# A change to a kernel

A Trainium2 kernel in raw Bass. Each change is traced through the code before it is run; then its result is given, and at the end why.

## The inputs

From the reference program:

~~~python
kernel_name = 'mk_gnn_ffn_d1_gnn_r8_d37eb0'
~~~

The reference program's inputs, by name, type and shape:

~~~text
x: float32 [6250, 256]
src: int32 [100000]
dst: int32 [100000]
L0_gnn_W1: float32 [512, 256]
L0_gnn_g1: float32 [512]
L0_gnn_b1: float32 [512]
L0_gnn_W2: float32 [256, 512]
L0_gnn_g2: float32 [256]
L0_gnn_b2: float32 [256]
L0_ffn_W1: float32 [256, 1024]
L0_ffn_b1: float32 [1024]
L0_ffn_Wg: float32 [1024, 8]
L0_ffn_bg: float32 [8]
L0_ffn_Wd: float32 [8, 1024, 256]
L0_ffn_bd: float32 [8, 256]
~~~

## The kernel

This version passes the check below. Parts that the changes do not touch are left out, as marked.

~~~python
from contextlib import ExitStack
import concourse.bass as bass
from concourse import mybir
F32, F16, I32, F32R = mybir.dt.float32, mybir.dt.float16, mybir.dt.int32, mybir.dt.float32r
I16, U8 = mybir.dt.int16, mybir.dt.uint8
ACT = mybir.ActivationFunctionType
ALU = mybir.AluOpType
AX = mybir.AxisListType
P = 128
N, C, IC, HID, NEXP, NE = 6250, 256, 512, 1024, 8, 100000
EPS = 1e-5
NT = -(-N // P)
NP_ = NT * P
LAST = N - (NT - 1) * P
KC, KI, KH = C // P, IC // P, HID // P
# ... lines 16 to 22 left out
ROLES = 3
SPAN = ((0, 2 * NT), (NT, 4 * NT), (3 * NT, 5 * NT))
# ... lines 25 to 30 left out
DENSE = (29, 30)
LAG = (3, 1)
NADJ = max(DENSE)
NG = NT - DENSE[0]
NBUILT = NT - NADJ
HALF = 64
WJ = -(-HALF // WIN)
WP = NADJ * P // HALF
WB = P // HALF * WJ
OHR = 4
TPG = 17
SLOTS = TPG * P
PARTS = (6, 6, 5)
PT = len(PARTS)
# ... lines 45 to 58 left out
assert N <= FAR and EROWS * EW == NE and EPAD >= NE + XT * P and SOME < EROWS < P
# ... lines 60 to 63 left out
W1ITEMS = KC * HID // 512
# ... lines 65 to 68 left out
def gnn_ffn_kernel(nc, x, src, dst, w1t, g1, b1, w2t, g2, b2, fw1, fb1, fwg, fbg, fwd, fbd, out, upto=99):
    with ExitStack() as ctx:
# ... lines 71 to 85 left out
        def at(name, off, shape, dt):
            return nc.alloc_sbuf_tensor_at(name, shape, dt, offset=base + off)
        R1, R2, R3, R4, R5 = 0, 52224, 102400, 152576, 177664
        END = 229368 - base
        m.at = at
        m.r1, m.r2, m.r3, m.r4, m.r5 = R1, R2, R3, R4, R5
        m.x = at("x_sb", R2, [P, NT, C], F32)
        m.table1 = at("table1", R1, [P, NT, 2 * C], F16)
        m.table2 = at("table2", R2, [P, NT, 2 * C], F16)
# ... lines 95 to 100 stand in the diff
        m.oh_x = at("oh_x", R3 + 54016, [P, XT, P], F16)
        m.wd_at, m.rows_at = R1, R1 + 4 * NEXP * KH * C
        m.ff_at = m.rows_at + 50976
        m.ring_at = m.ff_at + 36864
        assert m.ring_at + 24576 <= R5 + 2 * WJ * WP * 4
        m.rows = at("rows", m.rows_at, [P, NT, RW], F32)
        m.w1 = at("fw1_parts", m.ff_at, [P, W1ITEMS, 2, 512], F16)
# ... lines 108 to 116 left out
        m.id16 = small("id16", [P], F16)
        m.iota_r = small("iota_r", [P], F16)
        m.iota_k = small("iota_k", [KEYS], F16)
# ... lines 120 to 129 left out
        m.bn_g2 = small("bn_g2", [KC], F32)
        m.bn_b2 = small("bn_b2", [KC], F32)
# ... lines 132 to 141 left out
        spare = Place(m, R3 + 37632 + GR * BT * 4 * C)
# ... lines 143 to 146 left out
        assert spare.next <= R5
# ... lines 148 to 150 left out
        m.stats2 = m.at("stats2", R5 + take.next - R5 - KI * NSB * 24, [P, KC, NT, 6], F32)
        m.work = take.next
        m.ps = ctx.enter_context(nc.psum_tensor("ps", [P, 8, 512], F32))
# ... lines 154 to 156 left out
        m.xn_dram = nc.dram_tensor("xn_dram", [NP_, 2 * C], F16, kind="Internal").ap()
        m.w1_dram = nc.dram_tensor("w1_dram", [W1ITEMS, P, 2 * 512], F16, kind="Internal").ap()
        m.wd_dram = nc.dram_tensor("wd_dram", [WDITEMS, P, 2 * 512], F16, kind="Internal").ap()
        m.table_dram = nc.dram_tensor("table_dram", [NP_, 2 * C], F16, kind="Internal").ap()
        m.adj_dram = nc.dram_tensor("adj_dram", [NADJ, P, NT, P], F16, kind="Internal").ap()
# ... lines 162 to 169 left out
        m.agg = aggregate_tensors(m)
        m.w1_raw, m.s_w1raw = at("w1_raw", R3, [P, KC, IC], F32), m.middle_sem("d_raw")
# ... lines 172 to 186 left out
class Place:
    def __init__(self, m, start):
        self.m, self.next = m, start
    def __call__(self, name, shape, dt):
        size = mybir.dt.size(dt)
        for n in shape[1:]:
            size *= n
        t = self.m.at(name, self.next, shape, dt)
# ... lines 195 to 202 stand in the diff
    for _ in range(3):
        link(dve.tensor_tensor(t, y, y, ALU.mult))
        link(dve.scalar_tensor_tensor(t, t, -0.5, v, ALU.mult, ALU.mult))
        last = dve.scalar_tensor_tensor(y, t, 1.5, y, ALU.add, ALU.mult)
        link(last)
# ... lines 208 to 211 left out
def prepare(nc, m, a):
    SEG, SIGNS = 200, 8
    NS = EW // SEG
# ... lines 215 to 221 left out
    at = lambda name, off, shape, dt: m.at(name, off, shape, dt)
    dst_e, src_i = at("dst_e", m.r1, [P, SEG + EW], I32), at("src_i", m.r1 + 4000, [P, EW], I32)
    words = at("words", m.r1 + 7200, [P, EW], I32)
    d_hi, d_lo = at("d_hi", m.r1 + 10400, [P, NS, SEG], F16), at("d_lo", m.r1 + 12000, [P, NS, SEG], F16)
    low_i, delta = at("low_i", m.r3, [P, EW], I32), at("delta", m.r3 + 3200, [P, EW], F32)
    iota_s = at("iota_s", m.r3 + 6400, [P, MOST], F16)
    above = at("above", m.r3 + 8960, [P, 2, NS, MOST], F16)
    signs = at("signs", m.r3 + 29440, [P, SIGNS, SEG], F16)
    oh_l, oh_h = at("oh_l", m.r3 + 32640, [P, NS, P], F16), at("oh_h", m.r3 + 33664, [P, NS, NT], F16)
    below = at("below", m.r3 + 34080, [P, NS, NT], F16)
    assert NS * SEG == EW and MOST * 2 <= 8960 - 6400 and 8960 + 4 * NS * MOST <= 29440
# ... lines 233 to 237 left out
    assert take.next <= m.r3 + 37632 + GR * BT * 4 * C
    take = Place(m, m.r1 + 31232)
    slot_c, slot_s, chunk_t = (take(n, [P, WJ, WP], F16) for n in ("slot_c", "slot_s", "chunk_t"))
    third, digit, valid = (take(n, [P, WJ, WP], F16) for n in ("third", "digit", "valid"))
    rounded, bits = take("rounded", [P, WJ, WP], F32), take("bits", [P, WJ, WP], F32)
    in_group, odd, oddf = take("in_group", [P, WJ, 2], F16), take("odd", [WP, 1], I32), take("oddf", [WP, 1], F32)
    assert take.next <= m.r2
# ... lines 245 to 247 left out
    tri, ones16, hist = take("tri", [P, P], F16), take("ones16", [P, P], F16), take("hist", [P, NT], F16)
    step, lastrow = take("step", [P, P], F32), take("lastrow", [1, P], F32)
    head_i, head_f = take("head_i", [P, 2, NS], I32), take("head_f", [P, 2, NS], F32)
    head, head_q = take("head", [P, NS], F32), take("head_q", [P, len(SEARCH), NS], F32)
    sel, firstm = take("sel", [P, WJ], F32), take("firstm", [P, NADJ + 1, 2], F32)
# ... lines 253 to 263 left out
    assert take.next <= m.work + 8192
    S = m.short_sem
    s_xd, s_distp, s_disrow = S("a_xd"), S("a_distp"), S("a_disrow")
    disrow = m.at("disrow", m.r1 + 50176, [NT, P], F32)
    s_pad, s_dst, s_src, s_words, s_rows, s_kept = (S("a_" + n) for n in ("pad", "dst", "src", "words", "rows", "kept"))
# ... lines 269 to 290 left out
    assert len(STORES) == 7 and NT % GT == 0
    def sync(sp):
        rows = lambda of, p0, p1: of[p0 * EW:p1 * EW].rearrange("(p n) -> p n", n=EW)
        before = lambda p0, p1: bass.AP(a.dst.tensor, p0 * EW - SEG, [[EW, p1 - p0], [1, SEG]])
        sp.dma_start(dst_e[0:FULL, SEG:], rows(a.dst, 0, FULL)).then_inc(s_dst, 16)
        sp.dma_start(dst_e[1:81, 0:SEG], before(1, 81)).then_inc(s_dst, 16)
        sp.wait_ge(s_pad, 2)
        for p0, p1 in ((FULL, SOME), (SOME, EROWS)):
            sp.dma_start(dst_e[p0:p1, SEG:], rows(a.dst, p0, p1)).then_inc(s_dst, 16)
        for p0, p1 in ((81, SOME + 1), (SOME + 1, EROWS)):
            sp.dma_start(dst_e[p0:p1, 0:SEG], before(p0, p1)).then_inc(s_dst, 16)
# ... lines 302 to 315 left out
        sp.dma_start(m.dst_pad.rearrange("(p n) -> p n", n=EW), dst_e[:, SEG:]).then_inc(s_kept, 16)
        sp.dma_start(m.src_pad.rearrange("(p n) -> p n", n=EW), src_i[:, :]).then_inc(s_kept, 16)
# ... lines 318 to 322 left out
        sp.dma_start(m.dis_dram.rearrange("(t p) -> t p", p=P), disrow[:, :]).then_inc(m.agg.s_dis, 16)
# ... lines 324 to 327 left out
        sp.wait_ge(s_kept, 32)
    def scalar(act):
        act.wait_ge(s_nodeh, 1)
        n = 0
        for t0, t1 in SEARCH:
            for t in range(t0, t1):
# ... lines 334 to 336 left out
                act.activation(signs[:, n % SIGNS, :], m.ps[:, NEAR[n % 4], 0:SEG], ACT.Sign, bias=nodeh[:, t:t + 1], scale=-1.0,
# ... lines 338 to 348 left out
        act.wait_ge(s_kept, 32)
        act.wait_ge(s_rows, 16)
        for g, (t0, t1) in enumerate(STORES):
# ... lines 352 to 373 left out
    def gpsimd(pool):
# ... lines 375 to 383 left out
        pool.tensor_copy(half_words[:, :, 1], dst_e[:, SEG:]).then_inc(s_words, 1)
        for mat in (sel, m.id32, m.id16, step, lastrow):
# ... lines 386 to 403 left out
        pool.affine_select(out=step[:, :], in_=step[:, :], compare_op=ALU.not_equal, fill=-1.0,
# ... lines 405 to 412 left out
        pool.affine_select(out=step[:, :], in_=step[:, :], compare_op=ALU.not_equal, fill=1.0,
# ... lines 414 to 430 left out
    def tensor(pe):
        def search(q):
            t0, t1 = SEARCH[q]
            pe.wait_ge(s_above, q + 1)
            for t in range(t0, t1):
# ... lines 436 to 438 left out
                for k in range(NS):
                    rows = above[:, q % 2, k, (t - t0) * P:(t - t0 + 1) * P]
                    pe.matmul(m.ps[:, NEAR[n % 4], 0:SEG], rows, d_hi[:, k, :], start=k == 0, stop=False)
                    last = pe.matmul(m.ps[:, NEAR[n % 4], 0:SEG], rows, d_lo[:, k, :], start=False, stop=k == NS - 1)
# ... lines 443 to 466 left out
        pe.matmul(m.ps[:, 3, 0:NT], step[:, :], first[:, 0:NT], start=True, stop=False)
# ... lines 468 to 505 left out
    def vector(dve):
        link = chain_on(m, dve)
        dve.memset(dst_e[FULL:P, :], FAR).then_inc(s_pad, 1)
        dve.memset(dst_e[0:1, 0:SEG], 0).then_inc(s_pad, 1)
        dve.memset(src_i[FULL:P, :], 0).then_inc(s_pad, 1)
        dve.memset(m.x[:, NT - 1, :], 0.0).then_inc(s_xtail, 1)
        dve.memset(m.agg.oh_r[96:P, :, :, :], 1.0)
        dve.memset(m.agg.oh_k[96:P, :, :, NT:], BASEONE)
        dve.memset(m.agg.oh_k[96:P, :, 0, 0:NT], BASEONE)
        dve.memset(m.agg.oh_k[96:P, :, 1:, 0:NT], 0.0)
# ... lines 516 to 521 left out
        heads = dst_e[:, SEG:].rearrange("p (k n) -> p k n", n=SEG)[:, :, 0]
        link(dve.tensor_copy(head[:, :], heads))
        link(dve.memset(head[0:1, 0:1], -1.0))
        for q, (t0, t1) in enumerate(SEARCH):
            dve.tensor_scalar(head_q[:, q, :], head[:, :], -float(t0 * P), None, ALU.add)
        link(dve.tensor_tensor(delta[:, :], dst_e[:, SEG:], dst_e[:, 0:EW], ALU.subtract))
# ... lines 528 to 573 left out
        link(dve.tensor_scalar(rowf[:, :], rowf[:, :], float(SEG), float(SEG // 2), ALU.mult, ALU.add))
# ... lines 575 to 599 left out
        dve.sem_inc(s_first, 1)
# ... lines 601 to 609 left out
        dve.sem_inc(s_scale, 1)
# ... lines 611 to 613 left out
        dve.sem_inc(s_shift, 1)
# ... lines 615 to 624 left out
        dve.tensor_scalar(over[:NG, 1:2], b8f[:, :], float(SLOTS), None, ALU.is_gt).then_inc(s_over, 1)
        dve.sem_inc(s_col, 1)
# ... lines 627 to 639 left out
        for i in range(len(STORES) + 1):
# ... lines 641 to 644 left out
            if i == KEYS_AT:
                dve.wait_ge(s_keys, 2)
                dve.tensor_scalar(valid[:, :, :], slot_c[:, :, :], -2.25, 2.25, ALU.max, ALU.min)
                link(dve.tensor_tensor(by_half(slot_s), by_half(slot_c), in_group[:, :, :].unsqueeze(2).to_broadcast([P, WJ, NADJ, 2]), ALU.add))
# ... lines 649 to 656 left out
                dve.sem_inc(s_keyed, 1)
            if i == LISTS:
# ... lines 659 to 662 left out
                dve.sem_inc(s_lsp, 1)
# ... lines 664 to 670 left out
            if i == WEIGHTS - 1:
                scales[5](dve)
                scales[3](dve)
                dve.sem_inc(scales[4], 1)
            if i > 0:
                low(i - 1)
        for piece in range(NPIECE):
            self_loops(dve, m, 0, piece)
# ... lines 679 to 683 left out
def store_table(sp, m, table, t0, t1, s_out):
    sp.dma_start(m.table_dram[t0 * P:t1 * P, :].rearrange("(t p) c -> p t c", p=P), table[:, t0:t1, :]).then_inc(s_out, 16)
class Plan:
    def __init__(self, second):
        self.nd = DENSE[second]
        self.ng = NT - self.nd
        self.dense = range(self.ng, NT)
        self.nbat = self.ng * PT
        self.blk0, self.gb0 = second * DENSE[0], second * NG
        self.bat0 = PT * self.gb0
        self.lag = LAG[second]
    def batches(self, i):
        k, n = i - self.lag, self.nd - self.lag
# ... lines 697 to 699 left out
def built_order():
    order, at, extra = [], [], list(range(NBUILT, NG))
    for i in range(DENSE[0]):
# ... lines 703 to 706 left out
    return order + extra, at
ORDER, PLACE = built_order()
def groups_of(step):
    if step < 0:
        return range(0)
# ... lines 712 to 721 stand in the diff
assert all(groups_of(i).stop <= GPB * (PLACE[i] + 3) for i in range(DENSE[0]))
def window(w):
    half, j = divmod(w, WJ)
    return half, j, min(WIN, P - WIN * w)
def at_spot(groups, g):
    return [groups[SPOTS.index(g)]] if g in SPOTS and SPOTS.index(g) < len(groups) else []
def aggregate_tensors(m):
    a = Names()
    take = Place(m, m.work)
    m.oh_g = take("oh_g", [P, GOR, BT, P], F16)
# ... lines 732 to 734 left out
    a.oh_r, a.oh_k = take("oh_r", [P, OHR, ROLES, P], F16), take("oh_k", [P, OHR, ROLES, 3 * NT], F16)
    take = Place(m, m.r5 + PARTR * 2048)
    a.idl = take("x_idl", [P, P], F16)
# ... lines 738 to 741 left out
    a.at, a.at_i, a.blk_i = take("x_at", [P, 1], F32), take("x_at_i", [1, 1], I32), take("x_blk_i", [1, 1], I32)
# ... lines 743 to 745 left out
    assert take.next <= m.r5 + PACK * WJ * WP * 4
    take = Place(m, x_at)
    a.raw, a.parts, a.xshift = take("cv_raw", [P, RAWR, 512], F32), m.at("cv_parts", m.r5, [P, PARTR, 1024], F16), a.pick
    a.s_raw, a.s_put = [m.sem(f"cv_raw{q}") for q in range(RAWR)], [m.sem(f"cv_put{q}") for q in range(PARTR)]
    a.s_xs, a.s_cvhi, a.s_cvlo, a.s_zero = m.sem("cv_xs"), m.sem("cv_hi"), m.sem("cv_lo"), m.sem("cv_zero")
    a.s_abs, a.s_tail = m.sem("cv_abs"), m.sem("cv_tail")
    a.powers = ffn_powers(m)
    S = m.sem
# ... lines 754 to 761 stand in the diff
    a.x_oh, a.x_mm, a.x_tmp, a.x_tp, a.x_end = S("agg_x_oh"), S("agg_x_mm"), S("agg_x_tmp"), S("agg_x_tp"), S("agg_x_end")
    a.s_stats, a.x_init, a.x_seen = S("agg_stats"), S("agg_x_init"), S("agg_x_seen")
    return a
def convert(m, a, args):
# ... lines 766 to 776 left out
    def load(sp, n):
# ... lines 778 to 783 left out
        if what == "abs":
            k, q = divmod(i, NEXP // 2)
            from_, to = args.fwd[2 * q:2 * q + 2, k * P:(k + 1) * P, :].rearrange("e p c -> p e c"), raw(n).rearrange("p (e c) -> p e c", c=C)
        elif what == "x":
# ... lines 788 to 792 left out
        elif what == "w1":
            k, half = divmod(i, 2)
            from_, to = args.fw1[k * P:(k + 1) * P, half * 512:(half + 1) * 512], raw(n)
        else:
            e, k = divmod(i, KH // 2)
# ... lines 798 to 811 left out
    def high(act, n):
# ... lines 813 to 830 left out
        elif what == "w1":
# ... lines 832 to 840 left out
    def low(dve, n):
# ... lines 842 to 849 left out
        elif what == "w1":
# ... lines 851 to 856 left out
        if what == "x" and i == XITEMS - 1 - RAWR:
# ... lines 858 to 862 left out
            dve.sem_inc(a.s_cvlo, 1)
# ... lines 864 to 870 left out
def span(w):
    c0, c1 = SPAN[w % ROLES]
    last = WIN * (w % ROLES) + window(w)[2] - 1
    return c0, min(c1, (last // PACK + 1) * NT)
def one_hots(dve, m, n):
    a = m.agg
# ... lines 877 to 880 left out
    for i in windows_of(g):
        half, j, _ = window(i)
        w, (c0, c1) = 2 * (k - NBUILT) + half, span(i)
        dve.tensor_scalar(a.oh_r[some, n % OHR, i % ROLES, :], m.iota_r[some, :], m.keyrem[some, 1, j, w:w + 1], None, ALU.is_equal)
        last = dve.tensor_scalar(a.oh_k[some, n % OHR, i % ROLES, 0:c1 - c0], m.iota_k[some, c0:c1], m.keyrem[some, 0, j, w:w + 1],
                                 m.keyrem[some, 2, j, w:w + 1], ALU.is_equal, ALU.mult)
    last.then_inc(a.s_oh, 1)
def build_group(pe, m, n):
    a, g = m.agg, n % GPB
# ... lines 890 to 893 left out
    for i in windows_of(g):
        rows, keys, (c0, c1) = a.oh_r[:, n % OHR, i % ROLES, :], a.oh_k[:, n % OHR, i % ROLES, :], span(i)
        if made > c0:
            pe.matmul(bank[:, c0:made], rows, keys[:, 0:made - c0], start=False, stop=True)
        last = pe.matmul(bank[:, made:c1], rows, keys[:, made - c0:c1 - c0], start=True, stop=i == windows_of(g)[-1])
        made = c1
    last.then_inc(a.s_build, 1)
def keep_built(act, m, n):
    a = m.agg
    q, g = divmod(n, GPB)
    if g == 0 and q >= 3:
        act.wait_ge(a.s_kept[q % 3], 16 * NPIECE * (q // 3))
# ... lines 906 to 908 left out
    whole, rest = divmod(min(ROLES * WIN, P - d0), PACK)
    to = lambda at, wide, k: m.adj[:, q % 3, :, d0 + at:d0 + at + wide * k].rearrange("r c (g k) -> r c g k", k=k)
    last = act.activation(to(0, whole, PACK), counts[:, 0:whole, 0:PACK, :].rearrange("r g k c -> r c g k"), ACT.Copy)
    if rest:
        last = act.activation(to(PACK * whole, 1, rest), counts[:, whole:whole + 1, 0:rest, :].rearrange("r g k c -> r c g k"), ACT.Copy)
    last.then_inc(a.s_adj, 1)
def self_loops(dve, m, q, piece):
    a = m.agg
    d0, d1, last = PIECES[piece]
    dve.wait_ge(a.s_adj, GPB * q + last + 1)
    diag = m.adj[:, q % 3, ORDER[q], d0:d1]
    dve.tensor_tensor(diag, diag, m.id16[:, d0:d1], ALU.add).then_inc(a.s_loop, 1)
def loops_after(dve, m, n):
    q, g = divmod(n, GPB)
# ... lines 923 to 928 left out
def aggregate(nc, m, args, second, table, agg, dis, lead=None):
    a = m.agg
    p = Plan(second)
    nd, ng, nbat, blk0, bat0, gb0, batches, finished = p.nd, p.ng, p.nbat, p.blk0, p.bat0, p.gb0, p.batches, p.finished
    CHAIN = 21
    cv_load, cv_store, cv_high, cv_low, cv_first = convert(m, a, args)
    def items(k):
        if not second or k < 0:
# ... lines 937 to 941 left out
    assert len(items(nd - 1)) == 0 or not second
    pw_turn, pw_spread, pw_vector = a.powers
    POWERS = {11: 0, 13: 1, 15: 2} if second else {}
    TURNS = {11: pw_turn, 13: pw_spread} if second else {}
    def in_slot(n):
        return 16 * sum(PARTS[k % PT] for k in range(n % GR, n + 1, GR))
    landed = [16 * sum(PARTS[k % PT] for k in range(q, Plan(0).nbat, GR)) * second for q in range(GR)]
    def again(eng, before, each, after=None):
        nlev = eng.value_load(m.levels[0:1, 0:1], min_val=1, max_val=2)
        with eng.If(nlev > 1):
            before()
            with eng.Fori(0, ITEMS) as n:
                each(eng.snap(n + second * ITEMS))
            if after:
                after()
    def stats(dve, b):
        n = P if b < NT - 1 else LAST
        for h in range(KC):
            last = dve.bn_stats(m.stats2[:, h, b, :], agg[:, h, b * P:b * P + n])
        last.then_inc(a.s_stats, 1)
    def gather_one_hots(dve, n):
        if bat0 + n >= GOR:
            dve.wait_ge(a.s_gused, bat0 + n - GOR + 1)
        g, part = divmod(n, PT)
        for j in range(PARTS[part]):
            last = dve.tensor_scalar(m.oh_g[:, n % GOR, j, :], m.iota_r[:, :],
                                     m.gloc[:, g, part * BT + j:part * BT + j + 1], None, ALU.is_equal)
        last.then_inc(a.s_goh, 1)
# ... lines 970 to 978 stand in the diff
        dve.wait_ge(a.s_ghi, gb0 + g + 1)
        dve.scalar_tensor_tensor(m.tmp_g[:, g % 2, :], m.ps[:, 5 + g % 2, 0:C], dis[:, g:g + 1], m.tmp_g[:, g % 2, :],
                                 ALU.mult, ALU.add).then_inc(a.s_gev, 1)
    def v_main(dve):
        if second:
            cv_first(dve)
        for k in range(nd + 2):
            mine = batches(k - 1)
            groups = groups_of(k - 1) if not second else ()
            for g in range(STEPS):
                for n in at_spot(groups, g):
                    one_hots(dve, m, n)
                    loops_after(dve, m, n)
                if not second and k == LASTLOOP and g == STEPS - 1:
                    for piece in (2, 3):
                        self_loops(dve, m, NADJ - 1, piece)
# ... lines 995 to 1001 stand in the diff
                if g in (1, 2, 3):
                    for n in items(k - 1)[g - 1:g]:
                        cv_low(dve, n)
                if second and g == 11:
                    if 0 <= k - 3:
                        dve.wait_ge(a.s_dout, blk0 + k - 2)
# ... lines 1008 to 1013 left out
        if second:
            dve.wait_ge(a.s_dout, blk0 + nd)
            stats(dve, p.dense[nd - 1])
            for q in finished(nd - 1):
                dve.wait_ge(a.s_gout, gb0 + q + 1)
                stats(dve, q)
    def v_again(dve):
        def before():
# ... lines 1022 to 1025 left out
            before.n = 18 * second
            dve.wait_ge(a.s_dout, blk0 + nd)
            dve.wait_ge(a.s_gout, gb0 + ng)
            if second:
                dve.wait_ge(a.s_stats, NT)
            link(dve.memset(agg[:, :, :], 0.0))
# ... lines 1032 to 1039 left out
            for k in range(6):
# ... lines 1041 to 1043 left out
                dve.wait_ge(a.x_end, 6 * second + k + 1)
# ... lines 1045 to 1047 left out
        def each(it):
# ... lines 1049 to 1067 left out
            dve.sem_inc(a.x_at, 1)
# ... lines 1069 to 1077 left out
            dve.sem_inc(a.x_tmp, 1)
            dve.wait_ge(a.x_tp, it + 1)
            for h in range(KC):
                cols = bass.ds(b * P, P)
                link(dve.tensor_tensor(agg[:, h, cols], agg[:, h, cols], m.ps[:, 7, h * P:(h + 1) * P], ALU.add), 20 + h)
# ... lines 1083 to 1085 left out
        again(dve, before, each, after if second else None)
    def gather_batch(pe, n):
        g, part = divmod(n, PT)
        acc = m.ps[:, 5 + g % 2, :]
        if part == 0:
            if gb0 + g >= 2:
                pe.wait_ge(a.s_gev, gb0 + g - 1)
            pe.matmul(acc, m.id16[:, :], table[:, g, :], start=True, stop=False)
        pe.wait_ge(a.s_gat[n % GR], landed[n % GR] + in_slot(n))
        pe.wait_ge(a.s_goh, bat0 + n + 1)
        for j in range(PARTS[part]):
            last = pe.matmul(acc, m.oh_g[:, n % GOR, j, :], m.grows[:, n % GR, j, :],
                             start=False, stop=part == PT - 1 and j == PARTS[part] - 1)
        last.then_inc(a.s_gused, 1)
    def turn_gather(pe, g, i):
        pe.wait_ge(a.s_gev, gb0 + g + 1)
        if gb0 + g:
            pe.wait_ge(a.s_gout, gb0 + g)
        for h in range(KC):
            last = pe.transpose(m.ps[:, 7, C + h * P:C + (h + 1) * P], m.tmp_g[:, g % 2, h * P:(h + 1) * P], m.id32[:, :])
        last.then_inc(a.s_gtp, 1)
# ... lines 1107 to 1119 stand in the diff
            groups = groups_of(i) if not second else ()
            for c in range(NT):
                if c % 4 == 0 and c // 4 < len(groups):
                    build_group(pe, m, groups[c // 4])
                if c == 20:
                    for g in finished(i - 1):
                        turn_gather(pe, g, i)
                if c == 30 and i in TURNS:
                    TURNS[i](pe)
                if c in (6, 22, 38) and (6, 22, 38).index(c) < len(mine):
# ... lines 1130 to 1142 stand in the diff
        def each(it):
            pe.wait_ge(a.x_at, it + 1)
            pe.sem_inc(a.x_seen, 1)
            b = pe.value_load(a.blk_i[0:1, 0:1], min_val=0, max_val=NT - 1)
            pe.wait_ge(a.x_oh, it + 1)
            pe.wait_ge(a.x_gat, it * (16 * XT) + 16 * XT)
            pe.matmul(m.ps[:, 3, :], a.idl[:, :], table[:, bass.ds(b, 1), :].rearrange("p a c -> p (a c)"), start=True, stop=False)
# ... lines 1150 to 1153 left out
            for h in range(KC):
# ... lines 1155 to 1160 left out
    def a_out(act, b, at, s_tp, n, s_out):
        act.wait_ge(s_tp, n)
        act.activation(agg[:, :, b * P:(b + 1) * P], m.ps[:, 7, at:at + C].rearrange("p (h d) -> p h d", h=KC),
                       ACT.Copy).then_inc(s_out, 1)
    def a_main(act):
        for k in range(nd + 2):
            groups = groups_of(k - 1) if not second else ()
# ... lines 1168 to 1180 left out
    def p_main(pool):
        if second:
            for sem in m.middle:
                pool.sem_clear(sem)
        for n in range(nbat):
            g, part = divmod(n, PT)
            if bat0 + n >= GR:
                pool.wait_ge(a.s_gused, bat0 + n - GR + 1)
            for j in range(PARTS[part]):
                pool.indirect_dma_start(m.grows[:, n % GR, j, :], None, m.table_dram,
                                        bass.IndirectOffsetOnAxis(ap=m.gsrc[:, g, part * BT + j:part * BT + j + 1], axis=0)
                                        ).then_inc(a.s_gat[n % GR], 16)
    def p_again(pool):
        def each(it):
            pool.wait_ge(a.x_idx, it * 32 + 32)
            pool.sem_inc(a.x_seen, 1)
# ... lines 1197 to 1200 left out
    def load_dis(sp, i):
        n = blk0 + i
        if n >= DR:
            sp.wait_ge(a.s_dout, n - DR + 1)
        sp.dma_start(m.disb[:, n % DR, :], bass.AP(m.dis_dram.tensor, p.dense[i] * P, [[0, P], [1, P]])).then_inc(a.s_disb[n % DR], 16)
# ... lines 1206 to 1227 stand in the diff
            sp.wait_ge(a.s_dis, 16)
            for q in range(NADJ):
                if q < nd:
                    load_dis(sp, q)
                sp.wait_ge(a.s_loop, NPIECE * (q + 1))
                for c0, c1 in CHUNKS_OF:
                    sp.dma_start(m.adj_dram[ORDER[q] - NBUILT, :, c0:c1, :], m.adj[:, q % 3, c0:c1, :]).then_inc(a.s_kept[q % 3], 16)
            for q in range(3):
                sp.wait_ge(a.s_kept[q], 16 * NPIECE * len(range(q, NADJ, 3)))
                if q == 0:
                    sp.wait_ge(a.s_dense, 1 + max(i for i in range(nd) if PLACE[i] % 3 == 0))
                    sp.dma_start(m.w1_raw[:, :, :], args.w1t.rearrange("(k p) f -> p k f", p=P)).then_inc(m.s_w1raw, 16)
    def s_again(sp):
        def each(it):
            sp.wait_ge(a.x_at, it + 1)
            sp.sem_inc(a.x_seen, 1)
# ... lines 1244 to 1283 left out
def linear(nc, m, a):
    take = Place(m, m.work)
    w_hi, w_lo = take("w1_hi", [P, KC, IC], F32R), take("w1_lo", [P, KC, IC], F32R)
    u_hi, u_lo = take("u_hi", [P, 2, KC, SB], F32R), take("u_lo", [P, 2, KC, SB], F32R)
# ... lines 1288 to 1295 left out
    assert take.next <= m.r5
    wabs = m.at("w2_abs", m.r4 + 8192, [P, KI, C], F32)
    S = m.middle_sem
# ... lines 1299 to 1311 left out
    def walk1(eng, step):
        for n in range(3):
            step(n, n % 2, n)
        with eng.Fori(1, (NSB - 3) // 2) as k:
            step(2 * k + 1, 1, None)
            step(2 * k + 2, 0, None)
        for n in range(NSB - 2, NSB):
            step(n, n % 2, n)
    def walk2(eng, step):
        for n in range(HR):
            step(n, n, 0, n)
        with eng.Fori(1, NT // HR - 1) as k:
            for q in range(HR):
                step(HR * k + q, q, k, None)
        for n in range(NT // HR * HR - HR, NT):
            step(n, n % HR, n // HR, n)
    with nc.Block(no_gpsimd_drain=True) as block:
        @block.sync
        def _(sp):
            sp.dma_start(raw2[:, :, :], a.w2t.rearrange("(k p) c -> p k c", p=P)).then_inc(s_raw2, 16)
            for t0, t1 in STORES:
# ... lines 1333 to 1340 stand in the diff
            pool.memset(mh[:, :], -0.5).then_inc(s_mh, 1)
            pool.wait_ge(s_raw2, 16)
            pool.tensor_copy(w2_hi[:, :, :], raw2[:, :, :]).then_inc(s_w2hi, 1)
            pool.wait_ge(s_w2hi, 1)
            pool.tensor_tensor(w2_lo[:, :, :], raw2[:, :, :], w2_hi[:, :, :].bitcast(F32), ALU.subtract).then_inc(s_w2lo, 1)
# ... lines 1346 to 1350 left out
            def step(i, q, k, n):
# ... lines 1352 to 1357 left out
            walk2(pool, step)
        @block.vector
        def _(dve):
# ... lines 1361 to 1405 left out
            dve.sem_inc(s_tlo, 4)
# ... lines 1407 to 1425 left out
        def _(act):
            act.sem_inc(s_h, 4)
# ... lines 1428 to 1473 left out
        def _(pe):
            pe.sem_inc(s_mm, 4)
            pe.wait_ge(s_wlo, 1)
            def step1(s, par, n):
                pe.wait_ge(s_ulo, s + 1)
                for q in range(2):
# ... lines 1480 to 1482 left out
                    for f in (2 * q, 2 * q + 1):
                        for t, (w, u) in enumerate(((w_hi, u_hi), (w_lo, u_hi), (w_hi, u_lo))):
                            for k in range(KC):
                                last = pe.matmul(m.ps[:, 4 * par + f, 0:SB], w[:, k, f * P:(f + 1) * P], u[:, par, k, :],
                                                 start=t == 0 and k == 0, stop=t == 2 and k == KC - 1)
# ... lines 1488 to 1497 left out
            pe.sem_inc(s_mm2, 2)
            pe.wait_ge(s_w2lo, 1)
            def step2(i, q, k, n):
                pe.wait_ge(s_split, i + 1)
                pe.wait_ge(s_tlo, i + 1)
                for k, (h, w) in enumerate(((h_hi, w2_hi), (h_hi, w2_lo), (h_lo, w2_hi))):
# ... lines 1504 to 1508 left out
def finish_gnn(nc, m, a):
# ... lines 1510 to 1512 left out
    xnr = m.at("xn_ring", m.ring_at + RT * C * 4, [P, RT, 2 * C], F16)
    take = Place(m, m.work)
    mv2 = take("mv2", [P, KC, 2], F32)
    e2, ve2, mh, rs2 = take("e2", [P, 1], F32), take("ve2", [P, KC], F32), take("mh2", [P, NT], F32), take("rs2", [P, KC], F32)
    a2, b2, tmp = take("a2", [P, KC], F32), take("b2c", [P, KC], F32), take("tmp2", [P, KC], F32)
    st3, mv3 = take("st3", [P, NT, 6], F32), take("mv3", [P, NT, 2], F32)
    ve3, rs3, shift3 = take("ve3", [P, NT], F32), take("rs3", [P, NT], F32), take("shift3", [P, NT], F32)
    S = m.sem
# ... lines 1521 to 1523 left out
    pairs = [(2 * g, min(2, NT - 2 * g)) for g in range(-(-NT // 2))]
# ... lines 1525 to 1528 left out
    assert take.next <= m.work + 6144
    def sync(sp):
# ... lines 1531 to 1547 left out
        sp.wait_ge(s_h, len(pairs))
    def gpsimd(pool, beside):
# ... lines 1550 to 1552 left out
        pool.tensor_tensor(rs2[:, :], ve2[:, :], mh[:, :KC], ALU.pow).then_inc(s_rs, 1)
        for q, (t0, k) in enumerate(groups):
# ... lines 1555 to 1559 left out
    def vector(dve, beside):
        link = chain_on(m, dve)
        link(dve.tensor_tensor(e2[:, :], m.scale2[:, :], m.scale2[:, :], ALU.mult))
        for h in range(KC):
            last = dve.bn_aggr(mv2[:, h, :], m.stats2[:, h, :, :].rearrange("p a b -> p (a b)"))
        link(last)
        dve.scalar_tensor_tensor(ve2[:, :], e2[:, 0:1].to_broadcast([P, KC]), EPS, mv2[:, :, 1], ALU.mult, ALU.add).then_inc(s_ve, 1)
# ... lines 1567 to 1570 left out
        def residual(g):
            t0, k = pairs[g]
# ... lines 1573 to 1578 left out
        def stats(g):
            t0, k = pairs[g]
# ... lines 1581 to 1602 left out
        for g in range(len(pairs) + 1):
            if g < len(pairs):
# ... lines 1605 to 1611 left out
            if g == len(pairs) - 2:
                logit_weights()
        for q in range((len(pairs) - 1) // 2 - 1, len(groups)):
# ... lines 1615 to 1617 left out
    def scalar(act, beside):
        def affine(q):
            t0, k = groups[q]
            for h in range(KC):
# ... lines 1622 to 1639 left out
    def tensor(pe, beside):
        for g, (t0, k) in enumerate(pairs):
# ... lines 1642 to 1647 left out
            for i in range(k):
                acc = m.ps[:, g % 4, i * C:(i + 1) * C]
                for n in range(2):
                    pe.matmul(acc, m.id16[:, :], xnr[:, (t0 + i) % RT, n * C:(n + 1) * C], start=n == 0, stop=False)
                for h in range(KC):
                    last = pe.matmul(acc[:, h * P:(h + 1) * P], m.agg2[:, h, (t0 + i) * P:(t0 + i + 1) * P], m.id32[:, :],
                                     start=False, stop=h == KC - 1)
# ... lines 1655 to 1659 left out
        pe.wait_ge(s_x1, len(pairs))
# ... lines 1661 to 1663 left out
def ffn_bounds(m, a):
    raw = m.at("w1f_abs", m.r1 + 20480, [P, KC, HID], F32)
    take = Place(m, m.r1 + 28672)
    wg_abs, babs = take("wg_abs", [P, KH, NEXP], F32), take("babs", [P, KH], F32)
    S = m.short_sem
# ... lines 1669 to 1675 left out
    def on_tensor(pe):
        pe.wait_ge(s_wabs, 1)
        for h in range(KH):
            for k in range(KC):
                last = pe.matmul(m.ps[:, 6, h:h + 1], raw[:, k, h * P:(h + 1) * P], m.ones[:, 0:1], start=k == 0, stop=k == KC - 1)
# ... lines 1681 to 1690 left out
    def sums(dve):
# ... lines 1692 to 1694 left out
    return on_sync, on_tensor, on_vector, sums, s_bp, rest_on_vector, rest_on_sync
def ffn_powers(m):
# ... lines 1697 to 1706 left out
    def on_vector(dve, stage):
# ... lines 1708 to 1714 left out
        if stage == 0:
            dve.wait_ge(m.agg.s_abs, NABS)
# ... lines 1717 to 1722 left out
        elif stage == 1:
# ... lines 1724 to 1726 left out
        else:
# ... lines 1728 to 1735 left out
            dve.sem_inc(m.s_powers, 1)
    return turn, spread, on_vector
def ffn(nc, m, a, lead):
    m.wd = m.at("wd", m.wd_at, [P, NEXP, KH // 2, 2, 2, C], F16)
# ... lines 1740 to 1747 left out
assert MAXT * P >= N + NEXP * (P - 1) - P + 1 and REG >= NP_ + P
# ... lines 1749 to 1752 left out
def gate_weights(m):
    g = Names()
    take = Place(m, m.work + 6144)
    g.wg_raw, g.wg = take("wg_raw", [P, KH, NEXP], F32), take("wg", [P, KH, 2 * NEXP], F16)
# ... lines 1757 to 1760 left out
def gate(nc, m, a, lead):
# ... lines 1762 to 1764 left out
    tri, ones16 = take("tri", [P, P], F16), take("ones16", [P, P], F16)
# ... lines 1766 to 1770 left out
    oh, ohf = take("oh", [P, 2, QT, NEXP], F16), take("ohf", [P, 2, QT, NEXP], F32)
# ... lines 1772 to 1775 left out
    sums = take("sums", [64, 2, 4 + NEXP], F32)
    limit, after, mine = take("limit", [64, NEXP], F32), take("after", [64, NEXP], F32), take("mine", [64, NEXP], F32)
    before, most, table = take("before", [64, 1], F32), take("most", [64, 1], F32), take("table", [64, 2], F32)
# ... lines 1779 to 1784 left out
    xt_hi, xt_lo = take("q_xt_hi", [P, 2, KC, QT * P], F16), take("q_xt_lo", [P, 2, KC, QT * P], F16)
    hf = take("q_hf", [P, HFR, QT * P], F32)
    h_hi, h_lo = take("q_h16_hi", [P, HRING, QT * P], F16), take("q_h16_lo", [P, HRING, QT * P], F16)
    turned = [take(f"turned{n}", [P, QT, 4, KH, 32], F32) for n in range(2)]
    assert take.next <= m.r5 + 9120
# ... lines 1790 to 1793 left out
    assert LENT * RW * 4 >= 4 * QT * HID
    buffer_of = [0, 1, 0, 1, 0, 2, 1, 0, 2, 1, 0, 2, 1]
    S = m.sem
# ... lines 1797 to 1801 left out
    (s_const, s_oh, s_rk, s_slot, s_init, s_choose, s_place, s_lgfree, s_now, s_pow, s_prob, s_padded, s_table, s_tableT) = (S("i_" + n) for n in (
        "const", "oh", "rk", "slot", "init", "choose", "place", "lgfree", "now", "pow", "prob", "padded", "table", "tableT"))
# ... lines 1804 to 1816 left out
    def pair_cols(p):
        i, half = divmod(p, 2)
        return (slice(None), i % 2, slice(None), slice(half * 2 * P, (half * 2 + pair_tiles(p)) * P))
    def pair_bank(p):
        bank = 7 if p == 1 else XB
        return m.ps[:, bank, :].rearrange("p (k n) -> p k n", k=KC)[:, :, 0:pair_tiles(p) * P]
# ... lines 1823 to 1826 left out
    def room_turned(eng, i):
# ... lines 1828 to 1830 left out
        elif buffer_of[i] == 2:
            eng.wait_ge(s_scat[0], 16 * LENT)
    def turned_views(c):
        i, h = divmod(c, KH)
# ... lines 1835 to 1838 left out
    with nc.Block(no_gpsimd_drain=True) as block:
# ... lines 1840 to 1857 left out
        def _(pool):
# ... lines 1859 to 1862 left out
            pool.memset(sums[:, :, :], 0.0).then_inc(s_init, 1)
# ... lines 1864 to 1881 left out
            def high(c):
                i, h = divmod(c, KH)
# ... lines 1884 to 1917 left out
        def _(pe):
            def transpose(p):
# ... lines 1920 to 1923 left out
                for j in range(pair_tiles(p)):
                    for k in range(KC):
# ... lines 1926 to 1928 left out
            def hidden(c):
                i, h = divmod(c, KH)
# ... lines 1931 to 1935 left out
                half, at = divmod(h * P, 512)
                for q, (w, x) in enumerate(((0, xt_hi), (1, xt_hi), (0, xt_lo))):
# ... lines 1938 to 2045 left out
        def _(dve):
# ... lines 2047 to 2073 left out
            def choose(i):
# ... lines 2075 to 2088 left out
                dve.sem_inc(s_lgfree, 1)
                dve.sem_inc(s_now, 1)
# ... lines 2091 to 2121 left out
            def tile_table(beside):
# ... lines 2123 to 2145 left out
                dve.tensor_scalar(table[:, 1:2], table[:, 1:2], float(NEXP - 1), None, ALU.min).then_inc(s_table, 1)
# ... lines 2147 to 2194 left out
BODY = 8
HB = BODY // 2
def experts(nc, m, a):
# ... lines 2198 to 2201 left out
    x1t, part, outt = (take(n, [P, HB, C], F32) for n in ("x1_rows", "part_rows", "out_rows"))
# ... lines 2203 to 2208 left out
    S = m.sem
# ... lines 2210 to 2212 left out
    s_kept = [S(f"j_kept{q}") for q in range(BODY)]
# ... lines 2214 to 2223 left out
    def sync(sp):
        for i in range(MAXT):
# ... lines 2226 to 2230 left out
            for h in range(4):
                sp.dma_start(kept[32 * h:32 * h + 32, q, :].rearrange("p (b w) -> p b w", b=4), from_[h]).then_inc(s_kept[q], 16)
    def gpsimd(pool):
        pool.sem_inc(s_out, HB)
        pool.sem_inc(s_used, BODY)
        pool.wait_ge(m.s_again, 1)
        for i in range(MAXT):
            q = i % BODY
            pool.wait_ge(s_row[q], 16 * (i // BODY + 1))
            if i >= HB:
                pool.wait_ge(s_st[q % HB], 16 * (i // HB))
                pool.sem_inc(s_used, 1)
            pool.tensor_tensor(token[:, q:q + 1], r[:, q, C:C + 1].bitcast(I32), m.again[:, i:i + 1], ALU.add).then_inc(s_token, 1)
            pool.wait_ge(s_part, i + (HB + 1))
            pool.tensor_tensor(outt[:, q % HB, :], part[:, q % HB, :], x1t[:, q % HB, :], ALU.add).then_inc(s_out, 1)
# ... lines 2246 to 2251 left out
    def tensor(pe):
        pe.sem_inc(s_down, HB)
# ... lines 2254 to 2256 left out
        def step(i, q, k, n):
            e = pe.value_load(m.tile_exp[0:1, bass.ds(i, 1)], min_val=0, max_val=NEXP - 1)
            w = m.wd[:, bass.ds(e, 1), :, :, :, :].rearrange("p a k h t c -> p (a k) h t c")
            acc = m.ps[:, q % HB, 0:C]
# ... lines 2261 to 2268 left out
    def scalar(act):
        act.sem_inc(s_part, HB)
# ... lines 2271 to 2279 left out
        def step(i, q, k, n):
# ... lines 2281 to 2288 left out
            act.activation(part[:, q % HB, :], m.ps[:, q % HB, 0:C], ACT.Copy, scale=r[:, q, C + 3:C + 4]).then_inc(s_part, 1)
# ... lines 2290 to 2294 left out
    def vector(dve):
        dve.sem_inc(s_low, HB)
        def turn(i, q, uses):
            dve.wait_ge(s_kept[q], uses)
            dve.wait_ge(s_low, i + 1)
            dve.transpose(back[:, q % HB, :, :, :].rearrange("p b k w -> p (b k w)"), kept[:, q, :]).then_inc(s_turn, 1)
        def step(i, q, k, n):
# ... lines 2302 to 2332 left out
~~~

## The check

Each version is built for the chip and then run in the instruction-level simulator with its race detector on. The run must end, and the outputs must be finite and agree with the reference within bounds. A version can fail by a data race, a semaphore race, a deadlock, NaN or inf, wrong values, a read of memory that it has not written, or a refusal by the build. The simulator fills memory that was never written with NaN and refuses most reads of bytes that still belong to an earlier tile.

## Change 1, to the kernel above

~~~diff
--- before.py
+++ after.py
@@ -95,6 +95,8 @@
         m.agg1 = at("agg1", R2, [P, KC, NP_], F32)
         m.agg2 = at("agg2", R1, [P, KC, NP_], F32)
         m.adj = at("adj", R3, [P, 3, NT, P], F16)
+        m.pairs = at("adj_pairs", R3, [P, SLOTS, 2, SEG, P], F16)
+        assert SLOTS * 2 * SEG * P * 2 <= 37632
         m.grows = at("grows", R3 + 37632, [P, GR, BT, 2 * C], F16)
         m.tmp_g = at("tmp_g", R1 + 50176, [P, 2, C], F32)
         m.xrows = at("xrows", R3 + 37632, [P, XT, 2 * C], F16)
@@ -195,8 +197,14 @@
         self.next += -(-size // 32) * 32
         assert self.next <= self.m.end, (name, self.next - self.m.end)
         return t
-def back_slot(i):
-    return -i % 3
+SEG = 7
+SEGS = NT // SEG
+SLOTS = 10
+assert SEGS * SEG == NT
+def load_pair(sp, m, n):
+    pair, c0 = n // SEGS, n % SEGS * SEG
+    for b in range(2):
+        sp.dma_start(m.pairs[:, n % SLOTS, b, :, :], m.adj_dram[2 * pair + b, :, c0:c0 + SEG, :]).then_inc(m.agg.s_back[n % SLOTS], 16)
 def rsqrt(link, dve, y, v, t):
     link(dve.tensor_scalar(t.bitcast(I32), v.bitcast(I32), 1, None, ALU.arith_shift_right))
     link(dve.tensor_scalar(y.bitcast(I32), t.bitcast(I32), -1.0, float(0x5F3759DF), ALU.mult, ALU.add))
@@ -712,10 +720,12 @@
     return range(min(GPB + AHEAD * step, GPB * NADJ), min(GPB + AHEAD * (step + 1), GPB * NADJ))
 PIECES = ((0, 30, 1), (30, 75, 4), (75, 105, 6), (105, P, GPB - 1))
 NPIECE = len(PIECES)
-QUARTERS = (12, 24, 36)
 CHUNKS_OF = ((0, 13), (13, 25), (25, 37), (37, NT))
 DR = 4
-assert len(QUARTERS) == NPIECE - 1
+NSEG = DENSE[1] // 2 * SEGS
+assert DENSE[1] % 2 == 0 and NADJ == DENSE[1]
+def loads_at(step):
+    return [n for n in range(SLOTS, NSEG) if (2 * (n - SLOTS) + 1) // SEGS + 2 == step]
 LASTLOOP = next(k for k in range(1, DENSE[0] + 1) if groups_of(k - 1).stop == GPB * NADJ)
 assert GPB + AHEAD * DENSE[0] >= GPB * NADJ
 assert all(not len(groups_of(i)) or groups_of(i).start >= GPB * (PLACE[i] + 1) for i in range(DENSE[0]))
@@ -754,8 +764,8 @@
     a.s_oh, a.s_build, a.s_adj = S("agg_oh"), S("agg_build"), S("agg_adj")
     a.s_dense, a.s_dout, a.s_dis, a.s_disb = S("agg_dense"), S("agg_dout"), S("agg_dis"), [S(f"agg_disb{q}") for q in range(DR)]
     a.s_gat = [S(f"agg_gat{q}") for q in range(GR)]
-    a.s_kept, a.s_back = [S(f"agg_kept{q}") for q in range(3)], [S(f"agg_back{q}") for q in range(3)]
-    a.s_loop, a.s_quarter = S("agg_loop"), S("agg_quarter")
+    a.s_kept, a.s_back = [S(f"agg_kept{q}") for q in range(3)], [S(f"agg_back{q}") for q in range(SLOTS)]
+    a.s_loop, a.s_seg = S("agg_loop"), S("agg_seg")
     a.s_goh, a.s_gused = S("agg_goh"), S("agg_gused")
     a.s_ghi, a.s_gev, a.s_gtp, a.s_gout = S("agg_ghi"), S("agg_gev"), S("agg_gtp"), S("agg_gout")
     a.x_chain, a.x_at, a.x_idx, a.x_gat = S("agg_x_chain"), S("agg_x_at"), S("agg_x_idx"), S("agg_x_gat")
@@ -970,9 +980,14 @@
     def v_dense_out(dve, i):
         b = p.dense[i]
         n = blk0 + i
-        dve.wait_ge(a.s_dense, n + 1)
+        if second:
+            dve.wait_ge(a.s_dense, blk0 + (i | 1) + 1)
+            sums = m.ps[:, 3 + i // 2 % 2, :].rearrange("p (h b d) -> p h b d", h=KC, b=2)[:, :, i % 2, :]
+        else:
+            dve.wait_ge(a.s_dense, n + 1)
+            sums = m.ps[:, 3 + i % 2, 0:C].rearrange("p (h d) -> p h d", h=KC)
         dve.wait_ge(a.s_disb[n % DR], 16 * (n // DR + 1))
-        dve.scalar_tensor_tensor(agg[:, :, b * P:(b + 1) * P], m.ps[:, 3 + i % 2, 0:C].rearrange("p (h d) -> p h d", h=KC),
+        dve.scalar_tensor_tensor(agg[:, :, b * P:(b + 1) * P], sums,
                                  1.0 if second else 1.0 / T1SCALE, m.disb[:, n % DR, :].unsqueeze(1).to_broadcast([P, KC, P]),
                                  ALU.mult, ALU.mult).then_inc(a.s_dout, 1)
     def v_gather_out(dve, g):
@@ -995,7 +1010,11 @@
                 if g in (0, 4, 9) and (0, 4, 9).index(g) < len(mine):
                     gather_one_hots(dve, mine[(0, 4, 9).index(g)])
                 if g == 6 and 0 <= k - 2 < nd:
-                    v_dense_out(dve, k - 2)
+                    if not second:
+                        v_dense_out(dve, k - 2)
+                    elif k % 2 == 1:
+                        v_dense_out(dve, k - 3)
+                        v_dense_out(dve, k - 2)
                 if g == 8:
                     for q in finished(k - 2):
                         v_gather_out(dve, q)
@@ -1107,13 +1126,14 @@
     def t_main(pe):
         for i in range(nd + 1):
             if i < nd:
-                acc = m.ps[:, 3 + i % 2, 0:C]
-                if blk0 + i >= 2:
-                    pe.wait_ge(a.s_dout, blk0 + i - 1)
                 if second:
-                    pe.wait_ge(a.s_back[back_slot(i)], 16 * (NPIECE * (i // 3) + (NPIECE if i % 3 == 2 else 1)))
-                    adj = m.adj[:, back_slot(i), :, :]
+                    acc = m.ps[:, 3 + i // 2 % 2, :]
+                    if i % 2 == 0:
+                        pe.wait_ge(a.s_dout, blk0 + max(i - 2, 0))
                 else:
+                    acc = m.ps[:, 3 + i % 2, 0:C]
+                    if i >= 2:
+                        pe.wait_ge(a.s_dout, i - 1)
                     pe.wait_ge(a.s_loop, NPIECE * (PLACE[i] + 1))
                     adj = m.adj[:, PLACE[i] % 3, :, :]
             mine = batches(i)
@@ -1130,13 +1150,22 @@
                     gather_batch(pe, mine[(6, 22, 38).index(c)])
                 if i == 0 and lead:
                     pe.wait_ge(lead.s_lo, c // lead.tiles + 1)
-                if i < nd:
+                if i < nd and second:
+                    chunk, h = divmod(i % 2 * NT + c, KC)
+                    n = i // 2 * SEGS + chunk // SEG
+                    if chunk % SEG == 0 and h == 0:
+                        pe.wait_ge(a.s_back[n % SLOTS], 32 * (n // SLOTS + 1))
+                    for part in range(2):
+                        last = pe.matmul(acc[:, h * 2 * P:(h + 1) * 2 * P], table[:, chunk, part * C + h * P:part * C + (h + 1) * P],
+                                         m.pairs[:, n % SLOTS, :, chunk % SEG, :],
+                                         start=chunk == 0 and h == 0 and part == 0, stop=chunk == NT - 1 and h == KC - 1 and part == 1)
+                    if chunk % SEG == SEG - 1 and h == KC - 1:
+                        pe.sem_inc(a.s_seg, 1) if i % 2 and c == NT - 1 else last.then_inc(a.s_seg, 1)
+                elif i < nd:
                     for h in range(KC):
                         for part in range(2):
                             last = pe.matmul(acc[:, h * P:(h + 1) * P], table[:, c, part * C + h * P:part * C + (h + 1) * P], adj[:, c, :],
                                              start=c == 0 and h == 0 and part == 0, stop=c == NT - 1 and h == KC - 1 and part == 1)
-                    if second and c in QUARTERS:
-                        last.then_inc(a.s_quarter, 1)
             if i < nd:
                 last.then_inc(a.s_dense, 1)
     def t_again(pe):
@@ -1206,22 +1235,21 @@
     def s_main(sp):
         if second:
             for k in range(nd + 3):
-                if k < nd:
-                    load_dis(sp, k)
                 if k == 0:
                     for n in range(RAWR):
                         cv_load(sp, n)
-                for piece, (c0, c1) in enumerate(CHUNKS_OF):
-                    if 2 <= k < nd:
-                        if piece:
-                            sp.wait_ge(a.s_quarter, (NPIECE - 1) * (k - 2) + piece)
-                        elif k >= 3:
-                            sp.wait_ge(a.s_dense, blk0 + k - 2)
-                        sp.dma_start(m.adj[:, back_slot(k), c0:c1, :], m.adj_dram[k, :, c0:c1, :]).then_inc(a.s_back[back_slot(k)], 16)
+                    for n in range(SEGS, SLOTS):
+                        load_pair(sp, m, n)
+                for piece in range(NPIECE):
+                    for n in loads_at(k)[piece:piece + 1]:
+                        sp.wait_ge(a.s_seg, n - SLOTS + 1)
+                        load_pair(sp, m, n)
                     for n in items(k - 1)[piece:piece + 1]:
                         cv_store(sp, n)
                         if n + RAWR < NITEM:
                             cv_load(sp, n + RAWR)
+                if k < nd:
+                    load_dis(sp, k)
             for q in range(PARTR):
                 sp.wait_ge(a.s_put[q], 16 * len(range(q, NITEM - NABS, PARTR)))
         else:
@@ -1333,8 +1361,8 @@
                 sp.wait_ge(s_tlo, t1 + 4)
                 store_table(sp, m, m.table2, t0, t1, s_out)
                 if t1 * P >= NP_ // 2 > t0 * P:
-                    for k in range(2):
-                        sp.dma_start(m.adj[:, back_slot(k), :, :], m.adj_dram[k, :, :, :]).then_inc(m.agg.s_back[back_slot(k)], 16)
+                    for n in range(SEGS):
+                        load_pair(sp, m, n)
             sp.wait_ge(s_out, 16 * len(STORES))
         @block.gpsimd
         def _(pool):
~~~

### Trace

1. Hunks in order.
- `m.pairs` is laid at R3 over the `m.adj` bytes as [P, 10, 2, 7, 128] F16.
- `back_slot` goes. Module names `SEG`, `SEGS`, `SLOTS` and `load_pair` arrive.
- `QUARTERS` goes. `NSEG` and `loads_at` arrive.
- `s_back` grows from 3 to 10, and `s_quarter` becomes `s_seg`.
- `v_dense_out` reads paired sums, and `v_main` calls it twice on odd k.
- `t_main` (second) accumulates two blocks in one bank, 3 or 4, with N=256.
- `s_main` loads segments, and `load_dis` moves behind them.
- `linear` preloads segments 0..6 instead of two whole blocks.

2. Sizes. NT = 49, so SEGS = 7. A slot is 2*7*128*2 = 3584 bytes, and ten make 35840 <= 37632, below `grows`. `prepare` sets its own local SEG = 200, so the module SEG does not reach it.

3. Is `SLOTS` a new name? No: `SLOTS = TPG * P` = 2176 already stands at module level. The later `SLOTS = 10` wins for every function body. `dve.tensor_scalar(over[:NG, 1:2], b8f[:, :], float(SLOTS), None, ALU.is_gt)` now compares group counts with 10. The mean count is about 100000/49, near 2041, so an overflow is flagged for practically every group. By its name this feeds `m.levels` and the `again` branch (`nlev > 1`). That branch zeroes `agg` and sums anew, so it may still give right values. Hidden uses of `SLOTS` cannot be judged. It is a real unintended change with an uncertain result.

4. PSUM in the second aggregation. Pair 0 uses bank 3, pair 1 bank 4, pair 2 bank 3. Columns are h*256 + b*128 + d, matching the DVE view (h b d). 512 F32 fill one bank. `start` is true once per pair, at chunk 0, h 0, part 0. It clears the whole bank's bits, so h=1's first matmul overwrites where bits are clear, as the Trainium skill's PSUM page describes. Legal.

5. Bank reuse. i=0 and i=2 wait for `s_dout` 29, all of the first pass. i=4 waits for 31, so blocks 0 and 1 have been read. i=28 waits for 55, blocks 0..25. DVE at k=3 waits for `s_dense` 29+2 and reads both blocks; at k=31 it reads 28 and 29, and the loop ends at k=31. This closes.

6. Loop map. In step i, `divmod(i % 2 * 49 + c, 2)` gives chunks 0..24 (h=0) for i=0, and chunk 24 (h=1) up to 48 for i=1. All 98 (chunk, h) cases occur. n = 7*(i//2) + chunk//7 reaches 104, and NSEG = 105. `loads_at` starts at n=10: 1//7+2 = 2. n=104 gives 189//7+2 = 29, inside range(33). At most four loads fall in a step, and four pieces exist. Every segment is loaded once.

7. Load counts. Each use of a slot gives two DMAs, 32. PE waits for 32*(n//10+1). Slot reuse is gated by `s_seg` >= n-9, so two uses should not overlap if that count is honest.

8. Is `load_dis` late enough to lock? At k=4 it waits for `s_dout` 30, from DVE k=3, which needs PE i=1. At k=7 it waits for 33, block 3, from DVE k=5. No cycle appears.

9. Is the `s_seg` count honest? Most segments use `last.then_inc(a.s_seg, 1)`. The seventh of each pair, i odd and c=48, uses `pe.sem_inc(a.s_seg, 1)`, because the last matmul carries `s_dense`. No wait stands between that matmul and this increment. The Trainium skill's PSUM page says a semaphore increment on a sequencer instruction can fire while the matmul is in flight. Segment 6 then releases `load_pair(sp, m, 16)` into slot 6 while matmuls may still read it. It can also run before segment 5's own increment and help meet its threshold. If the builder's `sem_inc` drains first, this closes; the printed lines do not show that.

10. What lies under the preload in `linear`? Before, `back_slot` gave block 0 slot 0 and block 1 slot 2: bytes 0..12544 and 25088..37632 of R3. Slot 1, bytes 12544..25088, was left alone until the second aggregation at k=2. Now slots 0..6 cover 0..25088, which includes slot 1's bytes. Was slot 1 in use?

11. The preload stands in `if t1 * P >= NP_ // 2 > t0 * P`, once half the nodes have passed `s_tlo`. The hidden activations of `linear`, [P, KI, NP_] in F32, take 4*25088 = 100352 bytes. R2 holds `agg1`, then `table2`; R1 and R3 offer 50176 bytes each. Two channel chunks in R3 would lie at 0..25088 and 25088..50176. Their first halves of nodes are exactly 0..12544 and 25088..37632, the old preload's two pieces. Slot 1 would be the second node half of one chunk, unread at this moment. The declaration is left out, but the sizes, the half condition and the odd map `-i % 3` agree with this layout.

12. Follow it. Segments 0..2 end at 10752, and segment 3 covers 10752..14336, crossing 12544. Segments 4..6 lie wholly in the former slot 1. The SP queue issues them with about half the tiles unprocessed, and only `s_tlo` up to t1 precedes them. No wait covers later tiles. With the inferred layout, these DMA writes meet later ScalarE, VectorE or GpSimd reads with nothing between them.

13. Would all of R3 be free at half instead, with halves laid by node? Then slot 1 would have been equally available, and skipping it has no visible reason. The first pass does not supply one, since its slots are all finished before `linear`.

14. Other places. The seven extra semaphores cannot be totalled from what is printed. Moving operand N=256 with strided [2, 128] F16 is legal. Segments 7..9 land at 25088..35840 after `linear`, with no reader left there.

15. Ranking. The preload over the former slot 1 comes first and is nearly certain given the layout. The undrained `pe.sem_inc` is a second unordered overwrite in every pair. The `SLOTS` collision changes the path taken and adds risk. The forecast is a data race on the R3 bytes.

Verdict before the run: it fails with a data race (chance of passing: 14 in 100).

### Result

The version failed with a data race.

~~~text
RaceCondition: Single-core race (core 0)
WRITE(adj_pairs_55) without proper synchronization with prior op READ(h_all_14663) which is DVE instruction #6173, but this WRITE is only synchronized with DVE instructions through #6172. The current op is SDMA packets on HWDGE queue of SP (qSPDynamicHW) engines 0,1,2,3,4,5,6,7,8,9,10,11,12,13,14,15 (#394 on engine 0).
Prior Instruction I-15127 : DVE TensorTensor out=[dt.float32r@h_lo_14661_set+1024:[[2048, 128], [1, 512]]] in=[dt.float32@h_all_14663_set:R[DVE_tmp_15132][[51200, 128], [25600, 2], [6272, 2], [1, 128]], dt.float32@h_hi_14660_set+1024:[[2048, 128], [1, 512]]] op=AluOpType.subtract  update:S[f_split]++1
Current Instruction I-14684 :  SP DMACopy out=[dt.float16@adj_pairs_55_set+7168:[[17920, 128], [1, 896]]] in=[dt.float16@adj_dram_set+3584:[[6272, 128], [1, 896]]] queue=qSPDynamicHW mode=Copy oob_is_err=True cce_op=AluOpType.bypass single_packet=False ant_dge_precooked=True  update:S[agg_back4]+=16
~~~

## Trying a fix

Step 12 found it: `adj_pairs` offset +7168 is slot 4, bytes 14336 to 16128 of R3, while DVE #6173 still reads `h_all` for `h_lo`. Only slots 0 to 2 end below 12544. Steps 9 and 3 name two further slips, mended too: `pe.sem_inc` and the reused name `SLOTS`.

~~~diff
--- before.py
+++ after.py
@@ -96,6 +96,6 @@
         m.agg2 = at("agg2", R1, [P, KC, NP_], F32)
         m.adj = at("adj", R3, [P, 3, NT, P], F16)
-        m.pairs = at("adj_pairs", R3, [P, SLOTS, 2, SEG, P], F16)
-        assert SLOTS * 2 * SEG * P * 2 <= 37632
+        m.pairs = at("adj_pairs", R3, [P, PAIRSLOTS, 2, SEG, P], F16)
+        assert PAIRSLOTS * 2 * SEG * P * 2 <= 37632
         m.grows = at("grows", R3 + 37632, [P, GR, BT, 2 * C], F16)
         m.tmp_g = at("tmp_g", R1 + 50176, [P, 2, C], F32)
@@ -200,10 +200,10 @@
 SEG = 7
 SEGS = NT // SEG
-SLOTS = 10
+PAIRSLOTS = 10
 assert SEGS * SEG == NT
 def load_pair(sp, m, n):
     pair, c0 = n // SEGS, n % SEGS * SEG
     for b in range(2):
-        sp.dma_start(m.pairs[:, n % SLOTS, b, :, :], m.adj_dram[2 * pair + b, :, c0:c0 + SEG, :]).then_inc(m.agg.s_back[n % SLOTS], 16)
+        sp.dma_start(m.pairs[:, n % PAIRSLOTS, b, :, :], m.adj_dram[2 * pair + b, :, c0:c0 + SEG, :]).then_inc(m.agg.s_back[n % PAIRSLOTS], 16)
 def rsqrt(link, dve, y, v, t):
     link(dve.tensor_scalar(t.bitcast(I32), v.bitcast(I32), 1, None, ALU.arith_shift_right))
@@ -726,5 +726,5 @@
 assert DENSE[1] % 2 == 0 and NADJ == DENSE[1]
 def loads_at(step):
-    return [n for n in range(SLOTS, NSEG) if (2 * (n - SLOTS) + 1) // SEGS + 2 == step]
+    return [n for n in range(PAIRSLOTS, NSEG) if (2 * (n - PAIRSLOTS) + 1) // SEGS + 2 == step]
 LASTLOOP = next(k for k in range(1, DENSE[0] + 1) if groups_of(k - 1).stop == GPB * NADJ)
 assert GPB + AHEAD * DENSE[0] >= GPB * NADJ
@@ -765,5 +765,5 @@
     a.s_dense, a.s_dout, a.s_dis, a.s_disb = S("agg_dense"), S("agg_dout"), S("agg_dis"), [S(f"agg_disb{q}") for q in range(DR)]
     a.s_gat = [S(f"agg_gat{q}") for q in range(GR)]
-    a.s_kept, a.s_back = [S(f"agg_kept{q}") for q in range(3)], [S(f"agg_back{q}") for q in range(SLOTS)]
+    a.s_kept, a.s_back = [S(f"agg_kept{q}") for q in range(3)], [S(f"agg_back{q}") for q in range(PAIRSLOTS)]
     a.s_loop, a.s_seg = S("agg_loop"), S("agg_seg")
     a.s_goh, a.s_gused = S("agg_goh"), S("agg_gused")
@@ -1155,11 +1155,11 @@
                     n = i // 2 * SEGS + chunk // SEG
                     if chunk % SEG == 0 and h == 0:
-                        pe.wait_ge(a.s_back[n % SLOTS], 32 * (n // SLOTS + 1))
+                        pe.wait_ge(a.s_back[n % PAIRSLOTS], 32 * (n // PAIRSLOTS + 1))
                     for part in range(2):
                         last = pe.matmul(acc[:, h * 2 * P:(h + 1) * 2 * P], table[:, chunk, part * C + h * P:part * C + (h + 1) * P],
-                                         m.pairs[:, n % SLOTS, :, chunk % SEG, :],
+                                         m.pairs[:, n % PAIRSLOTS, :, chunk % SEG, :],
                                          start=chunk == 0 and h == 0 and part == 0, stop=chunk == NT - 1 and h == KC - 1 and part == 1)
-                    if chunk % SEG == SEG - 1 and h == KC - 1:
-                        pe.sem_inc(a.s_seg, 1) if i % 2 and c == NT - 1 else last.then_inc(a.s_seg, 1)
+                    if chunk % SEG == SEG - 1 and h == KC - 1 and chunk < NT - 1:
+                        last.then_inc(a.s_seg, 1)
                 elif i < nd:
                     for h in range(KC):
@@ -1237,11 +1237,15 @@
             for k in range(nd + 3):
                 if k == 0:
+                    for n in range(3, PAIRSLOTS):
+                        load_pair(sp, m, n)
                     for n in range(RAWR):
                         cv_load(sp, n)
-                    for n in range(SEGS, SLOTS):
-                        load_pair(sp, m, n)
                 for piece in range(NPIECE):
                     for n in loads_at(k)[piece:piece + 1]:
-                        sp.wait_ge(a.s_seg, n - SLOTS + 1)
+                        pair, seg = divmod(n - PAIRSLOTS, SEGS)
+                        if seg == SEGS - 1:
+                            sp.wait_ge(a.s_dense, blk0 + 2 * pair + 2)
+                        else:
+                            sp.wait_ge(a.s_seg, (SEGS - 1) * pair + seg + 1)
                         load_pair(sp, m, n)
                     for n in items(k - 1)[piece:piece + 1]:
@@ -1362,5 +1366,5 @@
                 store_table(sp, m, m.table2, t0, t1, s_out)
                 if t1 * P >= NP_ // 2 > t0 * P:
-                    for n in range(SEGS):
+                    for n in range(3):
                         load_pair(sp, m, n)
             sp.wait_ge(s_out, 16 * len(STORES))
~~~

Slots 0 to 2 end at byte 10752, tile 21, below the half already consumed; slots 3 to 9 load after `linear`. Each pair now gives six `s_seg` counts, and `s_dense` on the last matmul frees its seventh segment, so both thresholds follow completed matmuls. The old `SLOTS` regains 2176. The load order adds no printed cycle. Risks are semaphore totals, hidden uses of the bytes or names, and faults in code past the point where the first run stopped. Chance of passing: 79 in 100.

The patched version passed the check.

The run confirms that the three mended slips together satisfy the check; it was not run on a chip. It does not prove the `s_seg` and `SLOTS` hunks, which no run tested alone. The patch cures the race: segments 3 to 6 are no longer written during `linear`. The message names segment 4 only. Whether segment 3 had to move too turns on `STORES`, which is not printed. It gives up their overlap with `linear` and keeps the paired sums, the ten slots and the load of segments 0 to 2 there.

## Why change 1 failed

The deciding rule is the message's: a write must be ordered after the earlier read of its bytes. Before the change, `back_slot` held the preload to the first node halves of both R3 chunks, the part that the `s_tlo` wait already covered. A chip would be harmed too: no printed wait holds the DMA, so adjacency data can replace hidden activations before they are read.

The trace in hindsight. The forecast was right, by the real cause. Steps 10 to 12 decided it. Step 11 inferred an unprinted layout; the steps of 6272 and 25600 in the message confirm it.

Step 11's "R1 and R3 offer 50176 bytes each" counts R1 only up to `tmp_g`, at R1 + 50176; up to R2 it is 52224.

Step 3's name clash is real. The patched version renames the new count.

Step 9's trailing `pe.sem_inc` was not run to a report. The patched version drops it and waits on `s_dense`, raised by the matmul itself. Step 15's "in every pair" is false: the last load, segment 104, reuses the slot of segment 94, so the seventh segments of the last two pairs, 97 and 104, release no load.

To carry over. When a prefetch into reused memory is recut into new slots, map each early slot's bytes onto the old tensor's layout and check that a wait covers every earlier access to those bytes.
